# A change to a kernel

A Trainium2 kernel in Tile for eight cores. Each change is traced through the code before it is run; then its result is given, and at the end why.

## The inputs

From the reference program:

~~~python
kernel_name = 'mk_flamingo_gated_d1_seqx_r4_ea8c8d'
~~~

The reference program's inputs, by name, type and shape, before any split over the cores:

~~~text
x: bfloat16 [8, 256, 1024]
ctx_4096: bfloat16 [8, 256, 1024]
g_xattn: bfloat16 [1]
g_ffn: bfloat16 [1]
L0_ffn_rmsnorm_weight: bfloat16 [1024]
L0_ffn_Wg: bfloat16 [2752, 1024]
L0_ffn_Wu: bfloat16 [2752, 1024]
L0_ffn_Wd: bfloat16 [1024, 2752]
~~~

## The kernel

This version passes the check below.

~~~python
from contextlib import ExitStack
import itertools
import numpy as np
import concourse.bass as bass
from concourse import mybir
from concourse.libnrt import PhysicalAddress
from concourse.replica_groups import get_dma_mask_from_physical, logical_to_physical_core_id
BF = mybir.dt.bfloat16
F32 = mybir.dt.float32
F16 = mybir.dt.float16
ALU = mybir.AluOpType
ACTF = mybir.ActivationFunctionType
AX = mybir.AxisListType
ENG = mybir.EngineType
CORES = ("core_a", "core_b", "hbm")
GROUPS = [list(range(8))]
L, D, I = 256, 1024, 2752
RI = I // 8
LO = RI - 256
NB = 22
M16 = 1536.0
M32 = 12582912.0
def input_shard_spec():
    return {
        "x": (CORES, None, None),
        "ctx_4096": (CORES, None, None),
        "L0_ffn_Wg": (CORES, None),
        "L0_ffn_Wu": (CORES, None),
        "L0_ffn_Wd": (CORES, None),
    }
def _tables():
    t = np.arange(L)[:, None].astype(np.float64)
    k = np.arange(128)[None, :].astype(np.float64)
    fer = np.cos(2 * np.pi * k * t / 256) / 16
    fer[:, 0] = ((-1.0) ** np.arange(L)) / 16
    fei = -np.sin(2 * np.pi * k * t / 256) / 16
    fei[:, 0] = 0
    w = 2 * np.pi * (2 * k + 1) / 512
    for_ = np.cos(w * t) / 16
    foi = -np.sin(w * t) / 16
    forj, foij = for_.copy(), foi.copy()
    forj[255] -= for_.sum(0)
    foij[255] -= foi.sum(0)
    p = np.arange(L)[None, :].astype(np.float64)
    kk = np.arange(128)[:, None].astype(np.float64)
    ger = np.cos(2 * np.pi * kk * p / 256)
    ger[0] = 0.5 * ((-1.0) ** np.arange(L))
    gei = -np.sin(2 * np.pi * kk * p / 256)
    gei[0] = 0
    wo = 2 * np.pi * (2 * kk + 1) / 512
    gor = np.cos(wo * p)
    goi = -np.sin(wo * p)
    lin = np.full((L,), 1.0 / 512)
    lin[255] += 0.5
    two = lambda ms: [h for m in ms for h in (m[:128], m[128:])]
    fwd = np.concatenate(two((fer, fei, forj, foij, for_, foi)), axis=1)
    inv = np.concatenate([ger, gei, -gei, gor, goi, lin.reshape(2, 128).T], axis=1)
    return fwd.astype(np.float16), inv.astype(np.float16)
def kernel(tc, ins, outs):
    nc = tc.nc
    V, S, T, G = nc.vector, nc.scalar, nc.tensor, nc.gpsimd
    x, ctx = ins["x"], ins["ctx_4096"]
    wgd, wud, wdd = ins["L0_ffn_Wg"], ins["L0_ffn_Wu"], ins["L0_ffn_Wd"]
    out = outs[0]
    fwd_np, inv_np = _tables()
    fwd_d = nc.inline_tensor(fwd_np, name="dft_fwd")
    inv_d = nc.inline_tensor(inv_np, name="dft_inv")
    id16_d = nc.inline_tensor(np.eye(128, dtype=np.float16), name="id16")
    NR = (128, 128, LO)
    ws_d = [nc.dram_tensor(f"ws_d{k}", [2, 8 * NR[k]], F32) for k in range(3)]
    wsd_d = nc.dram_tensor("wsd_d", [D, 1], F32)
    with ExitStack() as es:
        consts = es.enter_context(tc.sbuf_pool(name="consts", bufs=1))
        ps = es.enter_context(tc.psum_pool(name="ps", bufs=1))
        def bank(tag, shape=(128, 512), dt=F32):
            return ps.tile(list(shape), dt, name=tag, bufs=2)
        ID = consts.tile([128, 128], F16, name="id16")
        wrm = consts.tile([128, D], BF, name="wrm")
        gv = consts.tile([128, 2], BF, name="gv")
        x1 = consts.tile([128, 2, D], F32, name="x1")
        qT = [[consts.tile([128, 4, 128], BF, name=f"qT{t}{h}") for h in range(2)] for t in range(2)]
        ln = consts.tile([128, 2, D], F16, name="ln")
        th = consts.tile([128, 2], F32, name="th")
        halfm = consts.tile([128, 2], F32, name="halfm")
        wsc = consts.tile([128, 8], F32, name="wsc")
        amx = consts.tile([128, 8], F32, name="amx")
        sq = consts.tile([128, 2], F32, name="sq")
        wsb = [consts.tile([128, 2, 1024], F32, name="wsb0"), None, None]
        snd = [consts.tile([128, 2, 8, NR[k]], BF, name=f"snd{k}") for k in range(3)]
        raws = [consts.tile([128, 2, D], BF, name=f"raw{k}", tag=f"raw{min(k, 1)}") for k in (0, 2)]
        raws = [raws[0], None, raws[1]]
        wtsA = es.enter_context(tc.sbuf_pool(name="wtsA", bufs=1, side="right"))
        wt0 = wtsA.tile([128, 8, 2, 8, 128], BF, name="wt0", tag="wt0")
        wts2 = tc.alloc_tile_pool(name="wts2", bufs=1, side="right")
        wt1 = wts2.tile([128, 8, 2, 8, 128], BF, name="wt1")
        wtl = wts2.tile([128, 16, 8 * LO], BF, name="wtl")
        wt01 = [wt0, wt1]
        attn = tc.alloc_tile_pool(name="attn", bufs=1)
        fwd = attn.tile([128, 12, 128], F16, name="fwd")
        inv_t = attn.tile([128, 5 * L + 2], F16, name="inv")
        inv = inv_t[:, 0:5 * L].rearrange("p (a b) -> p a b", a=5)
        linth = attn.tile([128, 2], F16, name="linth")
        xb = attn.tile([128, 2, D], BF, name="xb")
        cb = attn.tile([128, 2, D], BF, name="cb")
        FER, FEI, FORJ, FOIJ, FOR, FOI = [(fwd[:, 2 * i, :], fwd[:, 2 * i + 1, :]) for i in range(6)]
        GER, GEI, GEIN, GOR, GOI = range(5)
        for t in range(2):
            for h in range(2):
                (nc.sync if h == 0 else nc.scalar).dma_start(out=xb[:, t, 512 * h:512 * h + 512], in_=x[0, 128 * t:128 * t + 128, 512 * h:512 * h + 512])
        nc.sync.dma_start(out=cb[:, 0, :], in_=ctx[0, 0:128, :])
        nc.scalar.dma_start(out=fwd[:, 0:4, :], in_=fwd_d[:, 0:512].rearrange("p (a b) -> p a b", a=4))
        nc.sync.dma_start(out=cb[:, 1, :], in_=ctx[0, 128:256, :])
        nc.sync.dma_start(out=raws[0][:, 0, :], in_=wgd[0:128, :])
        nc.scalar.dma_start(out=gv[:, 0:1], in_=ins["g_xattn"][:].partition_broadcast(128))
        nc.scalar.dma_start(out=gv[:, 1:2], in_=ins["g_ffn"][:].partition_broadcast(128))
        nc.sync.dma_start(out=inv_t[:], in_=inv_d[:, :])
        nc.sync.dma_start(out=raws[0][:, 1, :], in_=wud[0:128, :])
        nc.sync.dma_start(out=ID[:], in_=id16_d[:, :])
        nc.sync.dma_start(out=fwd[:, 4:12, :], in_=fwd_d[:, 512:1536].rearrange("p (a b) -> p a b", a=8))
        nc.sync.dma_start(out=wrm[:], in_=ins["L0_ffn_rmsnorm_weight"][:].partition_broadcast(128))
        nc.sync.dma_start(out=raws[2][0:LO, 0, :], in_=wgd[256:RI, :])
        nc.sync.dma_start(out=raws[2][0:LO, 1, :], in_=wud[256:RI, :])
        G.memset(halfm[:], -0.5)
        wz = attn.tile([128, 512], BF, name="wz")
        G.memset(wz[:], 0.0)
        ms = es.enter_context(tc.manual_schedule(engines={ENG.PE, ENG.DVE, ENG.Activation, ENG.Pool}))
        wcm = tc.collective(replica_groups=GROUPS, shared_outs=[wt0[:], wt1[:], wtl[:]] + [w[:, :] for w in ws_d], sems=6, stream="w")
        cc = wcm.__enter__()
        def warm(n):
            pb = bank("pb")
            for _ in range(n):
                T.matmul(pb[:], lhsT=wz[:, 0:128], rhs=wz[:], start=True, stop=True)
        S.activation(th[:], halfm[:], ACTF.Tanh)
        warm(10)
        def absmax(k, g):
            n = NR[k]
            c = slice(2 * k + g, 2 * k + g + 1)
            V.tensor_reduce(amx[0:n, c], raws[k][0:n, g, :], AX.X, ALU.max, apply_absolute_value=True)
            V.tensor_scalar(wsc[0:n, c], amx[0:n, c], 1.0 / 127.0, 1e-8, ALU.mult, ALU.max)
            V.reciprocal(amx[0:n, c], wsc[0:n, c])
        def absmax0(g):
            c = slice(g, g + 1)
            V.tensor_reduce(amx[:, c], raws[0][:, g, :], AX.X, ALU.max, apply_absolute_value=True)
            yield
            V.tensor_scalar(wsc[:, c], amx[:, c], 1.0 / 127.0, 1e-8, ALU.mult, ALU.max)
            yield
            V.reciprocal(amx[:, c], wsc[:, c])
            yield
        def wquant(k, g, pool):
            n = NR[k]
            c = 2 * k + g
            wq = pool if isinstance(pool, bass.AP) else pool.tile([128, D], F16, name="wq", bufs=2)
            if (k, g) == (0, 0):
                G.tensor_scalar(wq[0:n, :], raws[k][0:n, g, :], amx[0:n, c:c + 1], M16, ALU.mult, ALU.add)
            else:
                S.activation(wq[0:n, :], raws[k][0:n, g, :], ACTF.Copy, bias=M16, scale=amx[0:n, c:c + 1])
            return wq
        def wtrans(k, wq):
            n = NR[k]
            pt = bank("pc", [128, 8, 128], F16)
            for d in range(8):
                T.transpose(pt[:, d, 0:n], wq[0:n, 128 * d:128 * d + 128], ID[0:n, 0:n])
            return pt
        def wevac(k, g, pt):
            S.activation(snd[k][:, g, :, :], pt[:, :, 0:NR[k]], ACTF.Copy, bias=-M16)
        def wsend_s(k):
            n = NR[k]
            for g in range(2):
                cc.remote_dma_broadcast_einops(ws_d[k][g:g + 1, :].rearrange("o (r n) -> (r n) o", n=n), wsc[0:n, 2 * k + g:2 * k + g + 1],
                                               remote_sem=cc.sems[3 + k], repeat="R c g -> S (R c) g")
            cc.wait_inc(cc.sems[3 + k], 32, acquire=[ws_d[k][:, :]])
            nc.sync.dma_start(out=wsb[k][:].rearrange("p g i -> p (g i)"),
                              in_=ws_d[k][:, :].rearrange("g i -> (g i)").partition_broadcast(128))
        def wsend(k):
            if k < 2:
                cc.remote_dma_broadcast_einops(wt01[k][:].rearrange("p r a b c -> p r (a b c)"), snd[k][:].rearrange("p a b c -> p (a b c)"),
                                               remote_sem=cc.sems[k], repeat="R p f -> S p R f")
            else:
                for g in range(2):
                    cc.remote_dma_broadcast_einops(wtl[:, 8 * g:8 * g + 8, :], snd[2][:, g, :, :],
                                                   remote_sem=cc.sems[2], repeat="R p b c -> S p b (R c)")
            cc.wait_inc(cc.sems[k], 16 if k < 2 else 32, acquire=[(wt01[k] if k < 2 else wtl)[:]])
        rot = itertools.cycle(("pa", "pd"))
        def dftmm(mat, src, cs):
            w = cs.stop - cs.start
            pb = bank(next(rot))
            for t in range(2):
                T.matmul(pb[:, 0:w], lhsT=mat[t], rhs=src[:, t, cs], start=(t == 0), stop=(t == 1))
            return pb[:, 0:w]
        ke = attn.tile([128, 2, D], F16, name="ke")
        uo = attn.tile([128, 2, D], F16, name="uo")
        qe = attn.tile([128, 2, D], F16, name="qe")
        xn = attn.tile([128, 2, D], F16, name="xn")
        aT = xn
        st1 = consts.tile([128, 2, 2, 6], F32, name="st1")
        mv1 = consts.tile([128, 2, 2], F32, name="mv1")
        rs1 = consts.tile([128, 2], F32, name="rs1")
        H2 = [slice(0, 512), slice(512, 1024)]
        CH = [slice(0, 512), slice(512, 1024)]
        def ln1(t):
            V.bn_aggr(mv1[:, t, :], st1[:, t, :, :].rearrange("p a b -> p (a b)"))
            yield
            V.tensor_scalar(rs1[:, t:t + 1], mv1[:, t, 1:2], 1e-5, None, ALU.add)
            G.tensor_tensor(rs1[:, t:t + 1], rs1[:, t:t + 1], halfm[:, 0:1], ALU.pow)
            yield
        def ln1s(t, h):
            V.bn_stats(st1[:, t, h, :], xb[:, t, 512 * h:512 * h + 512])
        l0, l1 = ln1(0), ln1(1)
        ln1s(0, 0)
        ln1s(0, 1)
        next(l0)
        ln1s(1, 0)
        next(l0)
        ln1s(1, 1)
        next(l1)
        next(l1)
        def kdft(c):
            for m, mat in enumerate((FER, FEI)):
                S.copy(ke[:, m, H2[c]], dftmm(mat, cb, H2[c]))
        pc4 = [attn.tile([128, 4, 512], F16, name=f"pc4{c}") for c in range(2)]
        def qdft(c):
            for m, mat in enumerate((FER, FEI)):
                S.copy(qe[:, m, H2[c]], dftmm(mat, xn, H2[c]))
        def outer(eng, out_, ab, bb, cols, m=slice(0, 2)):
            w = cols.stop - cols.start
            nm_ = m.stop - m.start
            eng.tensor_tensor(out_[:, 2 * m.start:2 * m.stop, cols].rearrange("p (m n) c -> p m n c", n=2),
                              ab[:, m, cols].unsqueeze(2).broadcast_to([128, nm_, 2, w]),
                              bb[:, :, cols].unsqueeze(1).broadcast_to([128, nm_, 2, w]), ALU.mult)
        def qprod(eng, c, cols):
            outer(eng, pc4[c], qe[:, :, H2[c]], ke[:, :, H2[c]], cols)
        def corr(jp):
            cp = bank("pb", [128, 2, L])
            for jj in range(2):
                j = 2 * jp + jj
                c, o = j // 4, 128 * (j % 4)
                for i, gi in enumerate((GER, GEIN, GEI, GER)):
                    T.matmul(cp[:, jj, :], lhsT=pc4[c][:, i, o:o + 128], rhs=inv[:, gi, :], start=(i == 0), stop=(i == 3))
            return cp
        tks = {}
        def tkA(j, co):
            m8 = attn.tile([128, 2, 16], F32, name="m8", bufs=2)
            for jj in range(2):
                V.max(m8[:, jj, 0:8], co[:, jj, :])
                yield
            tks[j] = [co, m8]
        def tkB(j):
            co, m8 = tks[j]
            nb = attn.tile([128, 2], F32, name="nb", bufs=2)
            e = attn.tile([128, 2, L], F16, name="e", bufs=2)
            mr = attn.tile([128, 2, L], F32, name="mr", bufs=2)
            V.tensor_scalar(nb[:], m8[:, :, 0], -2.0, None, ALU.mult)
            for jj in range(2):
                V.match_replace(mr[:, jj, :], m8[:, jj, 0:8], co[:, jj, :], -3.0e38)
            for jj in range(2):
                S.activation(e[:, jj, :], co[:, jj, :], ACTF.Exp, bias=nb[:, jj:jj + 1], scale=2.0)
            for jj in range(2):
                V.max(m8[:, jj, 8:16], mr[:, jj, :])
            tks[j].append(e)
        def tkC(j, eng):
            co, m8, e = tks[j]
            sm_ = attn.tile([128, 2], F32, name="sms", bufs=2)
            rc = attn.tile([128, 2], F32, name="rc", bufs=2)
            a = attn.tile([128, 2, L], F16, name="a", bufs=2)
            dg = attn.tile([128, 2, 128], F16, name="dg", bufs=2)
            for jj in range(2):
                V.scalar_tensor_tensor(a[:, jj, :], co[:, jj, :], m8[:, jj, 10:11], e[:, jj, :], ALU.is_ge, ALU.mult, accum_out=sm_[:, jj:jj + 1])
            V.reciprocal(rc[:], sm_[:])
            for jj in range(2):
                if eng is G:
                    G.tensor_scalar(dg[:, jj, :], IDT[:], rc[:, jj:jj + 1], 1.0, ALU.mult, ALU.mult)
                else:
                    eng.tensor_scalar(dg[:, jj, :], IDT[:], rc[:, jj:jj + 1], None, ALU.mult)
            tks[j] = (a, dg)
        def atr(j):
            a, dg = tks[j]
            pt = bank("pa", [128, 2, 2, 128])
            for jj in range(2):
                for h in range(2):
                    T.matmul(pt[:, h, jj, :], lhsT=a[:, jj, 128 * h:128 * h + 128], rhs=dg[:, jj, :], start=True, stop=True)
            S.copy(aT[:, :, 256 * j:256 * j + 256], pt[:].rearrange("p h j c -> p h (j c)"))
        def udft(c):
            for m, mat in enumerate((FORJ, FOIJ)):
                S.copy(uo[:, m, H2[c]], dftmm(mat, cb, H2[c]))
        AE = [attn.tile([128, 4, 512], F16, name="ae0")[:], qe[:].rearrange("p a (b c) -> p (a b) c", b=2)]
        PP = [attn.tile([128, 8, 512], F16, name=f"pp{c}")[:] for c in range(2)]
        def adft(j, h):
            c, cs = j // 2, slice(256 * (j % 2), 256 * (j % 2) + 256)
            pt = bank("pa", [128, 2, 256])
            for m in range(2):
                for t in range(2):
                    T.matmul(pt[:, m, :], lhsT=((FER, FEI), (FOR, FOI))[h][m][t], rhs=aT[:, t, 256 * j:256 * j + 256], start=(t == 0), stop=(t == 1))
            S.copy(AE[c][:, 2 * h:2 * h + 2, cs], pt[:])
        def aprod(eng, j, lo, hi):
            c = j // 2
            cols = slice(256 * (j % 2) + lo, 256 * (j % 2) + hi)
            ae, pp = AE[c], PP[c]
            outer(eng, pp[:, 0:4, :], ke[:, :, CH[c]], ae[:, 0:2, :], cols)
            outer(eng, pp[:, 4:8, :], uo[:, :, CH[c]], ae[:, 2:4, :], cols)
            eng.tensor_tensor(pp[:, 2::4, cols], pp[:, 2::4, cols], pp[:, 1::4, cols], ALU.subtract)
            eng.tensor_tensor(pp[:, 0::4, cols], pp[:, 0::4, cols], pp[:, 3::4, cols], ALU.add)
        st2 = consts.tile([128, 2, 2, 6], F32, name="st2")
        mv2 = consts.tile([128, 2, 2], F32, name="mv2")
        rr = consts.tile([128, 2], F32, name="rr")
        rr8 = consts.tile([128, 2], F32, name="rr8")
        nm = consts.tile([128, 2], F32, name="nm")
        mt = consts.tile([128, 2], F32, name="mt")
        dmy = consts.tile([128, 2], F32, name="dmy")
        iq = consts.tile([128, 2], F32, name="iq")
        pos = {}
        def oinit(c, tag):
            pos[c] = [bank(tag), bank(tag)]
            for t in range(2):
                T.matmul(pos[c][t][:], lhsT=ID[:], rhs=xb[:, t, CH[c]], start=True, stop=False)
                for i in range(2):
                    T.matmul(pos[c][t][:], lhsT=linth[:, i:i + 1].broadcast_to([128, 128]), rhs=cb[:, i, CH[c]], start=False, stop=False)
        def oinv(j):
            c, cs = j // 2, slice(256 * (j % 2), 256 * (j % 2) + 256)
            for t in range(2):
                for i, (gi, pi) in enumerate(((GEI, 2), (GOI, 6), (GER, 0), (GOR, 4))):
                    T.matmul(pos[c][t][:, cs], lhsT=inv[:, gi, 128 * t:128 * t + 128], rhs=PP[c][:, pi, cs], start=False, stop=(i == 3 and j % 2 == 1))
        def x1stats(t, q):
            V.bn_stats(st2[:, t, q, :], pos[q][t][:])
        def xnorm(t):
            V.tensor_scalar(xn[:, t, :], xb[:, t, :], mv1[:, t, 0:1], rs1[:, t:t + 1], ALU.subtract, ALU.mult)
        kdft(0)
        xnorm(0)
        xnorm(1)
        qdft(0)
        wq0 = []
        for _ in absmax0(0):
            pass
        wq0.append(wquant(0, 0, attn))
        su_ = absmax0(1)
        qprod(V, 0, slice(0, 256))
        qprod(V, 0, slice(256, 512))
        next(su_)
        kdft(1)
        qdft(1)
        rot = itertools.repeat("pa")
        co0 = corr(0)
        S.activation(th[:], gv[:], ACTF.Tanh)
        G.tensor_scalar(linth[:], inv_t[:, 5 * L:5 * L + 2], th[:, 0:1], 1.0, ALU.mult, ALU.mult)
        IDT = attn.tile([128, 128], F16, name="idt")
        G.tensor_scalar(IDT[:], ID[:], th[:, 0:1], 1.0, ALU.mult, ALU.mult)
        ta = tkA(0, co0)
        next(ta)
        next(su_)
        next(ta)
        next(su_)
        for _ in ta:
            pass
        wq0.append(wquant(0, 1, attn))
        wsend_s(0)
        qprod(G, 1, slice(192, 512))
        co1 = corr(1)
        tkB(0)
        pts = [wtrans(0, wq0[0])]
        udft(0)
        pts.append(wtrans(0, wq0[1]))
        wevac(0, 0, pts[0])
        wevac(0, 1, pts[1])
        for _ in tkA(1, co1):
            pass
        tkC(0, G)
        qprod(V, 1, slice(0, 192))
        wsend(0)
        oinit(0, "pd")
        co2 = corr(2)
        tkB(1)
        atr(0)
        for _ in tkA(2, co2):
            pass
        tkC(1, G)
        udft(1)
        adft(0, 0)
        co3 = corr(3)
        adft(0, 1)
        tkB(2)
        aprod(G, 0, 0, 256)
        atr(1)
        for _ in tkA(3, co3):
            pass
        tkC(2, G)
        adft(1, 0)
        adft(1, 1)
        tkB(3)
        oinit(1, "pc")
        tkC(3, V)
        atr(2)
        adft(2, 0)
        adft(2, 1)
        atr(3)
        aprod(V, 1, 0, 256)
        oinv(0)
        adft(3, 0)
        adft(3, 1)
        aprod(G, 2, 192, 256)
        aprod(V, 2, 0, 192)
        oinv(1)
        S.activation(dmy[:], th[:], ACTF.Silu)
        for t in range(2):
            S.copy(x1[:, t, CH[0]], pos[0][t][:])
        aprod(G, 3, 208, 256)
        aprod(V, 3, 0, 208)
        oinv(2)
        oinv(3)
        warm(14)
        pos2 = pos[1]
        def lnq(t):
            c = slice(t, t + 1)
            V.tensor_reduce(mt[:, c], ln[:, t, :], AX.X, ALU.max, apply_absolute_value=True)
            V.reciprocal(iq[:, c], mt[:, c])
            V.tensor_scalar(iq[:, c], iq[:, c], 127.0, rr8[:, c], ALU.mult, ALU.min)
            V.tensor_scalar(ln[:, t, :], ln[:, t, :], iq[:, c], M16, ALU.mult, ALU.add)
        def qtrans(t):
            pt = [bank("pb" if t else "pc", [128, 8, 128], F16) for h in range(2)]
            for d in range(8):
                T.transpose(pt[d // 4][:, d % 4, :], ln[:, t, 128 * d:128 * d + 128], ID[:])
            for h in range(2):
                S.activation(qT[t][h][:], pt[h][:, 0:4, :], ACTF.Copy, bias=-M16)
        def agg(t):
            c = slice(t, t + 1)
            V.bn_aggr(mv2[:, t, :], st2[:, t, :, :].rearrange("p a b -> p (a b)"))
            V.tensor_scalar(nm[:, c], mv2[:, t, 0:1], -1.0, None, ALU.mult)
            V.tensor_scalar(rr[:, c], mv2[:, t, 1:2], 1.0 + 1e-6, 1e-11, ALU.mult, ALU.add)
            G.tensor_tensor(rr[:, c], rr[:, c], halfm[:, 0:1], ALU.pow)
            G.tensor_scalar(rr8[:, c], rr[:, c], 1e8, 1.0, ALU.mult, ALU.mult)
        for t in range(2):
            x1stats(t, 0)
        x1stats(0, 1)
        agg(0)
        S.copy(x1[:, 0, 512:1024], pos2[0][:])
        S.activation(ln[:, 0, 0:512], x1[:, 0, 0:512], ACTF.Identity, bias=nm[:, 0:1])
        S.copy(x1[:, 1, 512:1024], pos2[1][:])
        V.scalar_tensor_tensor(ln[:, 0, 512:1024], x1[:, 0, 512:1024], mv2[:, 0, 0:1], wrm[:, 512:1024], ALU.subtract, ALU.mult)
        V.tensor_tensor(ln[:, 0, 0:512], ln[:, 0, 0:512], wrm[:, 0:512], ALU.mult)
        lnq(0)
        x1stats(1, 1)
        agg(1)
        qtrans(0)
        S.activation(ln[:, 1, :], x1[:, 1, :], ACTF.Identity, bias=nm[:, 1:2])
        attn.release()
        ffn = es.enter_context(tc.sbuf_pool(name="ffn", bufs=1, reuse_waits="tile"))
        wsb[2] = ffn.tile([128, 2, 8 * LO], F32, name="wsbl")
        wsb[1] = ffn.tile([128, 2, 1024], F32, name="wsb1")
        hb = ffn.tile([128, 2, I], F16, name="hb")
        q2T = ffn.tile([128, 2, NB, 128], BF, name="q2T")
        rawd = ffn.tile([128, I], BF, name="rawd")
        wdq = ffn.tile([128, I], F16, name="wdq")
        sndd = ffn.tile([128, NB, 128], BF, name="sndd")
        wdtB = ffn.tile([128, 8, 6, 128], BF, name="wdtB")
        mxp = ffn.tile([128, 2, 6], F32, name="mxp")
        m2 = ffn.tile([128, 2], F32, name="m2")
        s2 = ffn.tile([128, 2], F32, name="s2")
        i2 = ffn.tile([128, 2], F32, name="i2")
        dax = ffn.tile([128, 4], F32, name="dax")
        raws[1] = consts.tile([128, 2, D], BF, name="raw1b", tag="raw0")
        nc.sync.dma_start(out=raws[1][:, 0, :], in_=wgd[128:256, :])
        nc.sync.dma_start(out=raws[1][:, 1, :], in_=wud[128:256, :])
        nc.sync.dma_start(out=rawd[:], in_=wdd[:, :])
        G.memset(sndd[64:128, NB - 1, :], 0.0)
        def gmm(k, t, o, w, g):
            pb = bank("pd" if g else "pa")
            for d in range(8):
                if k < 2:
                    T.matmul(pb[:, 0:w].rearrange("p (r c) -> p r c", c=128), lhsT=qT[t][d // 4][:, d % 4, :],
                             rhs=wt01[k][:, o // 128:(o + w) // 128, g, d, :], start=(d == 0), stop=(d == 7))
                else:
                    T.matmul(pb[:, 0:w], lhsT=qT[t][d // 4][:, d % 4, :], rhs=wtl[:, 8 * g + d, o:o + w], start=(d == 0), stop=(d == 7))
            return pb
        BASE = (0, 1024, 2048)
        CI = {(0, 0): 0, (0, 512): 1, (1, 0): 2, (1, 512): 3, (2, 0): 4, (2, 352): 5}
        def gact(k, t, o, w, pg):
            gs = ffn.tile([128, 512], F32, name="gs", bufs=2)
            sg = ffn.tile([128, 512], F32, name="sg", bufs=2)
            V.scalar_tensor_tensor(gs[:, 0:w], pg[:, 0:w], sq[:, t:t + 1], wsb[k][:, 0, o:o + w], ALU.mult, ALU.mult)
            S.activation(sg[:, 0:w], gs[:, 0:w], ACTF.Silu)
            G.tensor_tensor(sg[:, 0:w], sg[:, 0:w], wsb[k][:, 1, o:o + w], ALU.mult)
            return sg
        def uact(k, t, o, w, pu, sg):
            hs = hb[:, t, BASE[k] + o:BASE[k] + o + w]
            V.scalar_tensor_tensor(hs, pu[:, 0:w], sq[:, t:t + 1], sg[:, 0:w], ALU.mult, ALU.mult)
            V.tensor_reduce(mxp[:, t, CI[(k, o)]:CI[(k, o)] + 1], hs, AX.X, ALU.max, apply_absolute_value=True)
        dsrc = rawd[:].rearrange("p (r c) -> p r c", r=8)
        def wd_absmax(k):
            V.tensor_reduce(dax[:, k:k + 1], rawd[:, (0, 1024, 2048)[k]:(1024, 2048, I)[k]], AX.X, ALU.max, apply_absolute_value=True)
        def wd_scale():
            V.tensor_reduce(amx[:, 6:7], dax[:, 0:3], AX.X, ALU.max)
            V.tensor_scalar(wsc[:, 6:7], amx[:, 6:7], 1.0 / 127.0, 1e-8, ALU.mult, ALU.max)
            V.reciprocal(amx[:, 6:7], wsc[:, 6:7])
        def wd_quant(k):
            n = NR[k]
            V.tensor_scalar(wdq[:, 1024 * k:1024 * k + 8 * n].rearrange("p (r c) -> p r c", r=8),
                            dsrc[:, :, 128 * k:128 * k + n], amx[:, 6:7], M16, ALU.mult, ALU.add)
        def tr22(src, j0, dst):
            nj = min(8, NB - j0)
            pt = bank("pb" if j0 == 8 else "pc", [128, 8, 128], F16)
            for j in range(nj):
                n = 128 if j0 + j < 21 else 64
                T.transpose(pt[0:n, j, :], src[:, 128 * (j0 + j):128 * (j0 + j) + n], ID[:])
            if j0 + nj == NB:
                S.activation(dst[:, j0:NB - 1, :], pt[:, 0:nj - 1, :], ACTF.Copy, bias=-M16)
                S.activation(dst[0:64, NB - 1, :], pt[0:64, nj - 1, :], ACTF.Copy, bias=-M16)
            else:
                S.activation(dst[:, j0:j0 + nj, :], pt[:, 0:nj, :], ACTF.Copy, bias=-M16)
        def q2quant(t):
            c = slice(t, t + 1)
            V.tensor_reduce(m2[:, c], mxp[:, t, :], AX.X, ALU.max)
            V.tensor_scalar(s2[:, c], m2[:, c], 1.0 / 127.0, 1e-8, ALU.mult, ALU.max)
            V.reciprocal(i2[:, c], s2[:, c])
            for a, b in ((0, 1024), (1024, 2048), (2048, I)):
                V.tensor_scalar(hb[:, t, a:b], hb[:, t, a:b], i2[:, c], M16, ALU.mult, ALU.add)
        def q2trans(t):
            for j0 in (0, 8, 16):
                tr22(hb[:, t, :], j0, q2T[:, t, :, :])
        st = {}
        def sqs():
            V.tensor_tensor(sq[:], mt[:], rr[:], ALU.mult)
            V.tensor_scalar(sq[:], sq[:], 1.0 / 127.0, 1e-8, ALU.mult, ALU.max)
        def after(n):
            if n == 0:
                st["wq2"] = []
                for g in range(2):
                    absmax(2, g)
                    st["wq2"].append(wquant(2, g, ffn))
                wsend_s(2)
                V.tensor_tensor(ln[:, 1, :], ln[:, 1, :], wrm[:], ALU.mult)
                lnq(1)
                sqs()
                pts = [wtrans(2, st["wq2"][g]) for g in range(2)]
                for g in range(2):
                    wevac(2, g, pts[g])
                wsend(2)
                qtrans(1)
                st["wq1"] = []
                for g in range(2):
                    absmax(1, g)
                    st["wq1"].append(wquant(1, g, wdq[:, 1024 * g:1024 * g + 1024]))
                wsend_s(1)
            if n == 2:
                pts = [wtrans(1, st["wq1"][g]) for g in range(2)]
                for g in range(2):
                    wevac(1, g, pts[g])
                wsend(1)
            if n in (1, 2, 3):
                wd_absmax(n - 1)
            if n == 3:
                wd_scale()
            if n == 4:
                for k in range(3):
                    wd_quant(k)
            if n == 5:
                tr22(wdq[:], 0, sndd)
            if n == 6:
                tr22(wdq[:], 8, sndd)
            if n == 7:
                tr22(wdq[:], 16, sndd)
                wcm.__exit__(None, None, None)
                wdtA = st["wdtA"] = wtsA.tile([128, 8, 16, 128], BF, name="wdtA", tag="wt0")
                with tc.collective(replica_groups=GROUPS, shared_outs=[wdtA[:], wdtB[:], wsd_d[:, :]], sems=3, stream="w") as cd:
                    cd.remote_dma_broadcast_einops(wsd_d[:, :], wsc[:, 6:7], remote_sem=cd.sems[1], repeat="R p f -> S (R p) f")
                    cd.remote_dma_broadcast_einops(wdtA[:].rearrange("p r b c -> p r (b c)"),
                                                   sndd[:, 0:16, :].rearrange("p b c -> p (b c)"), remote_sem=cd.sems[0], repeat="R p f -> S p R f")
                    cd.remote_dma_broadcast_einops(wdtB[:].rearrange("p r b c -> p r (b c)"),
                                                   sndd[:, 16:22, :].rearrange("p b c -> p (b c)"), remote_sem=cd.sems[2], repeat="R p f -> S p R f")
                    cd.wait_inc(cd.sems[1], 16, acquire=[wsd_d[:, :]])
                    cd.wait_inc(cd.sems[0], 16, acquire=[wdtA[:]])
                    cd.wait_inc(cd.sems[2], 16, acquire=[wdtB[:]])
            if n == 9:
                q2quant(0)
            if n == 10:
                q2trans(0)
        units = [(k, t, o, w) for k, t in ((0, 0), (0, 1), (2, 0), (2, 1), (1, 0), (1, 1))
                 for o, w in (((0, 512), (512, 512)) if k < 2 else ((0, 352), (352, 352)))]
        pend = None
        for n, (k, t, o, w) in enumerate(units):
            pg = gmm(k, t, o, w, 0)
            if n == 0:
                pu = gmm(k, t, o, w, 1)
                after(0)
            sg = gact(k, t, o, w, pg)
            if pend:
                uact(*pend)
            if 0 < n < 4:
                after(n)
            if n:
                pu = gmm(k, t, o, w, 1)
            pend = (k, t, o, w, pu, sg)
            if n in (9, 11):
                uact(*pend)
                pend = None
            if n >= 4:
                after(n)
        wts2.release()
        wdtA = st["wdtA"]
        tail = es.enter_context(tc.sbuf_pool(name="tail", bufs=1, side="right"))
        wsd_bc = tail.tile([128, D], F32, name="wsd_bc")
        nc.sync.dma_start(out=wsd_bc[:], in_=wsd_d[:, :].rearrange("d o -> (d o)").partition_broadcast(128))
        q2quant(1)
        V.tensor_scalar(wsd_bc[:], wsd_bc[:], th[:, 1:2], None, ALU.mult)
        GRP = [(0, 0, 512), (0, 512, 512), (1, 0, 512), (1, 512, 256), (1, 768, 256)]
        ob = tail.tile([128, 2, D], BF, name="ob")
        gat = [tail.tile([128, 8, w], BF, name=f"gat{i}") for i, (t, o, w) in enumerate(GRP)]
        with tc.collective(replica_groups=GROUPS, shared_outs=[g[:] for g in gat], sems=len(GRP), stream="o") as co:
            for i, (t, o, w) in enumerate(GRP):
                hs = slice(o, o + w)
                po = bank("pd" if i % 2 else "pa")
                r0, r1 = o // 128, (o + w) // 128
                for j in range(NB):
                    n = 128 if j < 21 else 64
                    rhs = wdtA[0:n, r0:r1, j, :] if j < 16 else wdtB[0:n, r0:r1, j - 16, :]
                    T.matmul(po[:, 0:w].rearrange("p (r c) -> p r c", c=128), lhsT=q2T[0:n, t, j, :], rhs=rhs, start=(j == 0), stop=(j == NB - 1))
                if i == 0:
                    q2trans(1)
                y = tail.tile([128, 512], F32, name="yo", bufs=2)
                V.scalar_tensor_tensor(y[:, 0:w], po[:, 0:w], s2[:, t:t + 1], wsd_bc[:, hs], ALU.mult, ALU.mult)
                V.tensor_tensor(ob[:, t, hs], y[:, 0:w], x1[:, t, hs], ALU.add)
            for arm in tc.SwitchCoreId([ENG.Pool, ENG.SP]):
                rank = arm.logical % 8
                root = logical_to_physical_core_id(arm.logical - rank, arm.node_id_4, trn_type="TRN2")
                pa = PhysicalAddress.from_phys(root)
                if rank == 0:
                    co.wait_entry_barrier(synchronizes=[g[:] for g in gat])
                for i, (t, o, w) in enumerate(GRP):
                    if rank:
                        co.remote_dma(gat[i][:, rank, :], ob[:, t, o:o + w], remote_sem=co.sems[i], pid=pa.pnc, routing_id=pa.rid,
                                      dma_engine_mask=get_dma_mask_from_physical(arm.pa.phys, root))
                    else:
                        nc.sync.dma_start(out=out[0, 128 * t:128 * t + 128, o:o + w], in_=ob[:, t, o:o + w])
                        total = sum(bin(get_dma_mask_from_physical(logical_to_physical_core_id(arm.logical + r, arm.node_id_4, trn_type="TRN2"), root)).count("1")
                                    for r in range(1, 8))
                        co.wait_inc(co.sems[i], total, acquire=[gat[i][:]])
                        nc.sync.dma_start(out=out[1:8, 128 * t:128 * t + 128, o:o + w].rearrange("b p c -> p b c"), in_=gat[i][:, 1:8, :])
~~~

## The check

Each version is built for the chip and then run in the instruction-level simulator with its race detector on. The run must end, and the outputs must be finite and agree with the reference within bounds. A version can fail by a data race, a semaphore race, a deadlock, NaN or inf, wrong values, a read of memory that it has not written, or a refusal by the build. The simulator fills memory that was never written with NaN and refuses most reads of bytes that still belong to an earlier tile. Tile gives a tile its slot at its first write; tiles of one tag take their slots in the order in which the code first writes them, while other ready work may be reordered; a deadlock over slots is found when the kernel is built. The race detector takes semaphore waits and drains, with what follows from them, as order. Queue order serves between TensorE's matmuls and transposes, except in the row-tile case below; on another engine it does not order a compute instruction's write after an earlier compute instruction's read, whatever the distance. It also counts as data races, when nothing orders them, two engines on one PSUM bank and 32-partition quadrant, reads included; two matmuls from different row tiles of one tiling mode into one bank and quadrant; and two Pool instructions in which different Q7 cores both read or both write the same 16 partitions, the cores being counted from each operand's start partition. A wait on an engine's compute instruction covers its earlier compute instructions. Most reads of SBUF or PSUM bytes last written under another tensor's name are refused, padding included.

## Change 1, to the kernel above

~~~diff
--- before.py
+++ after.py
@@ -244,7 +244,7 @@
                 V.max(m8[:, jj, 0:8], co[:, jj, :])
                 yield
             tks[j] = [co, m8]
-        def tkB(j):
+        def tkB(j, hook=None):
             co, m8 = tks[j]
             nb = attn.tile([128, 2], F32, name="nb", bufs=2)
             e = attn.tile([128, 2, L], F16, name="e", bufs=2)
@@ -252,19 +252,24 @@
             V.tensor_scalar(nb[:], m8[:, :, 0], -2.0, None, ALU.mult)
             for jj in range(2):
                 V.match_replace(mr[:, jj, :], m8[:, jj, 0:8], co[:, jj, :], -3.0e38)
+                if hook and jj == 0:
+                    hook()
             for jj in range(2):
                 S.activation(e[:, jj, :], co[:, jj, :], ACTF.Exp, bias=nb[:, jj:jj + 1], scale=2.0)
             for jj in range(2):
                 V.max(m8[:, jj, 8:16], mr[:, jj, :])
             tks[j].append(e)
-        def tkC(j, eng):
+        def tkC(j):
             co, m8, e = tks[j]
             sm_ = attn.tile([128, 2], F32, name="sms", bufs=2)
+            a = attn.tile([128, 2, L], F16, name="a", bufs=2)
+            for jj in range(2):
+                V.scalar_tensor_tensor(a[:, jj, :], co[:, jj, :], m8[:, jj, 10:11], e[:, jj, :], ALU.is_ge, ALU.mult, accum_out=sm_[:, jj:jj + 1])
+            tks[j] = (a, sm_)
+        def tkD(j, eng):
+            a, sm_ = tks[j]
             rc = attn.tile([128, 2], F32, name="rc", bufs=2)
-            a = attn.tile([128, 2, L], F16, name="a", bufs=2)
             dg = attn.tile([128, 2, 128], F16, name="dg", bufs=2)
-            for jj in range(2):
-                V.scalar_tensor_tensor(a[:, jj, :], co[:, jj, :], m8[:, jj, 10:11], e[:, jj, :], ALU.is_ge, ALU.mult, accum_out=sm_[:, jj:jj + 1])
             V.reciprocal(rc[:], sm_[:])
             for jj in range(2):
                 if eng is G:
@@ -291,12 +296,16 @@
                 for t in range(2):
                     T.matmul(pt[:, m, :], lhsT=((FER, FEI), (FOR, FOI))[h][m][t], rhs=aT[:, t, 256 * j:256 * j + 256], start=(t == 0), stop=(t == 1))
             S.copy(AE[c][:, 2 * h:2 * h + 2, cs], pt[:])
-        def aprod(eng, j, lo, hi):
+        def aprod(eng, j, lo, hi, parts=(0, 1, 2)):
             c = j // 2
             cols = slice(256 * (j % 2) + lo, 256 * (j % 2) + hi)
             ae, pp = AE[c], PP[c]
-            outer(eng, pp[:, 0:4, :], ke[:, :, CH[c]], ae[:, 0:2, :], cols)
-            outer(eng, pp[:, 4:8, :], uo[:, :, CH[c]], ae[:, 2:4, :], cols)
+            if 0 in parts:
+                outer(eng, pp[:, 0:4, :], ke[:, :, CH[c]], ae[:, 0:2, :], cols)
+            if 1 in parts:
+                outer(eng, pp[:, 4:8, :], uo[:, :, CH[c]], ae[:, 2:4, :], cols)
+            if 2 not in parts:
+                return
             eng.tensor_tensor(pp[:, 2::4, cols], pp[:, 2::4, cols], pp[:, 1::4, cols], ALU.subtract)
             eng.tensor_tensor(pp[:, 0::4, cols], pp[:, 0::4, cols], pp[:, 3::4, cols], ALU.add)
         st2 = consts.tile([128, 2, 2, 6], F32, name="st2")
@@ -308,9 +317,10 @@
         dmy = consts.tile([128, 2], F32, name="dmy")
         iq = consts.tile([128, 2], F32, name="iq")
         pos = {}
-        def oinit(c, tag):
-            pos[c] = [bank(tag), bank(tag)]
-            for t in range(2):
+        def oinit(c, tag, ts=(0, 1)):
+            if c not in pos:
+                pos[c] = [bank(tag), bank(tag)]
+            for t in ts:
                 T.matmul(pos[c][t][:], lhsT=ID[:], rhs=xb[:, t, CH[c]], start=True, stop=False)
                 for i in range(2):
                     T.matmul(pos[c][t][:], lhsT=linth[:, i:i + 1].broadcast_to([128, 128]), rhs=cb[:, i, CH[c]], start=False, stop=False)
@@ -320,7 +330,7 @@
                 for i, (gi, pi) in enumerate(((GEI, 2), (GOI, 6), (GER, 0), (GOR, 4))):
                     T.matmul(pos[c][t][:, cs], lhsT=inv[:, gi, 128 * t:128 * t + 128], rhs=PP[c][:, pi, cs], start=False, stop=(i == 3 and j % 2 == 1))
         def x1stats(t, q):
-            V.bn_stats(st2[:, t, q, :], pos[q][t][:])
+            V.bn_stats(st2[:, t, q, :], x1[:, 1, 0:512] if (t, q) == (1, 0) else pos[q][t][:])
         def xnorm(t):
             V.tensor_scalar(xn[:, t, :], xb[:, t, :], mv1[:, t, 0:1], rs1[:, t:t + 1], ALU.subtract, ALU.mult)
         kdft(0)
@@ -362,8 +372,9 @@
         wevac(0, 1, pts[1])
         for _ in tkA(1, co1):
             pass
-        tkC(0, G)
+        tkC(0)
         qprod(V, 1, slice(0, 192))
+        tkD(0, G)
         wsend(0)
         oinit(0, "pd")
         co2 = corr(2)
@@ -371,40 +382,44 @@
         atr(0)
         for _ in tkA(2, co2):
             pass
-        tkC(1, G)
+        tkC(1)
         udft(1)
         adft(0, 0)
         co3 = corr(3)
+        tkB(2, lambda: tkD(1, G))
+        atr(1)
         adft(0, 1)
-        tkB(2)
         aprod(G, 0, 0, 256)
-        atr(1)
         for _ in tkA(3, co3):
             pass
-        tkC(2, G)
+        tkC(2)
         adft(1, 0)
         adft(1, 1)
-        tkB(3)
-        oinit(1, "pc")
-        tkC(3, V)
+        oinit(1, "pc", (0,))
+        tkB(3, lambda: tkD(2, V))
         atr(2)
+        aprod(V, 1, 0, 256, (0,))
+        tkC(3)
+        tkD(3, V)
         adft(2, 0)
         adft(2, 1)
+        oinit(1, "pc", (1,))
         atr(3)
-        aprod(V, 1, 0, 256)
+        aprod(V, 1, 0, 256, (1, 2))
         oinv(0)
         adft(3, 0)
         adft(3, 1)
-        aprod(G, 2, 192, 256)
-        aprod(V, 2, 0, 192)
+        aprod(G, 2, 208, 256)
+        aprod(V, 2, 0, 208)
         oinv(1)
         S.activation(dmy[:], th[:], ACTF.Silu)
+        aprod(G, 3, 224, 256)
+        aprod(V, 3, 0, 224)
+        oinv(2)
+        oinv(3)
+        x1stats(0, 0)
         for t in range(2):
             S.copy(x1[:, t, CH[0]], pos[0][t][:])
-        aprod(G, 3, 208, 256)
-        aprod(V, 3, 0, 208)
-        oinv(2)
-        oinv(3)
         warm(14)
         pos2 = pos[1]
         def lnq(t):
@@ -412,7 +427,8 @@
             V.tensor_reduce(mt[:, c], ln[:, t, :], AX.X, ALU.max, apply_absolute_value=True)
             V.reciprocal(iq[:, c], mt[:, c])
             V.tensor_scalar(iq[:, c], iq[:, c], 127.0, rr8[:, c], ALU.mult, ALU.min)
-            V.tensor_scalar(ln[:, t, :], ln[:, t, :], iq[:, c], M16, ALU.mult, ALU.add)
+            for h in range(2):
+                V.tensor_scalar(ln[:, t, H2[h]], ln[:, t, H2[h]], iq[:, c], M16, ALU.mult, ALU.add)
         def qtrans(t):
             pt = [bank("pb" if t else "pc", [128, 8, 128], F16) for h in range(2)]
             for d in range(8):
@@ -426,17 +442,16 @@
             V.tensor_scalar(rr[:, c], mv2[:, t, 1:2], 1.0 + 1e-6, 1e-11, ALU.mult, ALU.add)
             G.tensor_tensor(rr[:, c], rr[:, c], halfm[:, 0:1], ALU.pow)
             G.tensor_scalar(rr8[:, c], rr[:, c], 1e8, 1.0, ALU.mult, ALU.mult)
-        for t in range(2):
-            x1stats(t, 0)
         x1stats(0, 1)
         agg(0)
+        S.activation(ln[:, 0, 0:512], x1[:, 0, 0:512], ACTF.Identity, bias=nm[:, 0:1])
+        V.scalar_tensor_tensor(ln[:, 0, 512:1024], pos2[0][:], mv2[:, 0, 0:1], wrm[:, 512:1024], ALU.subtract, ALU.mult)
         S.copy(x1[:, 0, 512:1024], pos2[0][:])
-        S.activation(ln[:, 0, 0:512], x1[:, 0, 0:512], ACTF.Identity, bias=nm[:, 0:1])
-        S.copy(x1[:, 1, 512:1024], pos2[1][:])
-        V.scalar_tensor_tensor(ln[:, 0, 512:1024], x1[:, 0, 512:1024], mv2[:, 0, 0:1], wrm[:, 512:1024], ALU.subtract, ALU.mult)
         V.tensor_tensor(ln[:, 0, 0:512], ln[:, 0, 0:512], wrm[:, 0:512], ALU.mult)
         lnq(0)
+        x1stats(1, 0)
         x1stats(1, 1)
+        S.copy(x1[:, 1, 512:1024], pos2[1][:])
         agg(1)
         qtrans(0)
         S.activation(ln[:, 1, :], x1[:, 1, :], ACTF.Identity, bias=nm[:, 1:2])
~~~

### Trace

1. Hunks, in order.
 - `tkB` gains `hook`, called after the first `match_replace`.
 - `tkC` keeps the two `scalar_tensor_tensor`. `tkD` takes the reciprocal and `dg`. Tags: `sms`, `a`, `rc`, `dg`, bufs 2 each.
 - `aprod` gains `parts`.
 - `oinit` gains `ts`, so tag `pc` is filled in two goes.
 - `x1stats(1, 0)` reads `x1[:, 1, 0:512]`.
 - The attention sequence is reordered. The Pool splits move from 192 to 208 (j=2) and from 208 to 224 (j=3).
 - The `S.copy` of `pos[0]` moves behind `oinv(3)`, with `x1stats(0,0)` in front.
 - `lnq` writes its result in two halves.
 - The LN2 head is reordered, and its second half reads `pos2[0]` in PSUM.

2. Tuple shapes in `tks`. `tkA` stores `[co, m8]`, `tkB` appends `e`, `tkC` unpacks three and stores `(a, sm_)`, `tkD` unpacks two and stores `(a, dg)`, and `atr` unpacks that. Calls for j=0: tkA, tkB, tkC, tkD, atr. For j=1: `tkC(1)`, then `tkB(2, lambda: tkD(1, G))`, then `atr(1)`. For j=2: `tkC(2)`, then `tkB(3, lambda: tkD(2, V))`, then `atr(2)`. For j=3: `tkC(3)`, `tkD(3, V)`, then `atr(3)`. Every call finds its form; the lambdas carry constants, so no late binding.

3. Do the double-buffered SBUF slots still turn over? PE, DVE, Activation and Pool follow code order under `manual_schedule`.
 - `dg(2)` takes the slot of `dg(0)`, read by `atr(0)`, which is earlier on PE. `dg(3)` takes that of `dg(1)`, read by `atr(1)`, which precedes `adft(0, 1)`.
 - `a(2)` follows `atr(0)`; `a(3)` in `tkC(3)` follows `atr(1)`.
 - `sms(2)` needs the reciprocal of `tkD(0)`; `sms(3)` needs that of `tkD(1)`, which runs inside `tkB(2)`. Both stand earlier on DVE. The order is also carried by waits: `a(3)` waits for `atr(1)`, which waits for `dg(1)` on Pool, which waits for the reciprocal.
 - `rc(2)` and `rc(3)` replace ones read by Pool in `dg(0)` and `dg(1)`, both earlier.
 - `m8(3)`, `e(3)`, `mr(3)` replace j=1 tiles, last read in or before `tkC(1)`, which precedes `tkB(2)`.
 Each needed release stands earlier in the code.

4. Could the hooks close a cycle across engines? For `tkB(2)`: DVE runs nb(2), mr(2) jj=0, reciprocal(1), mr(2) jj=1, then max. Pool runs `dg(1)` on reciprocal(1). PE runs `atr(1)` after `corr(3)`. Activation runs Exp(2) twice, then the copy of `atr(1)`, then that of `adft(0, 1)`. Exp(2) needs nb(2) and `co2` only. `corr(3)` needs the `pb` slot of `co1`, whose last reader is `tkC(1)`, ahead of `tkB(2)` on DVE. No edge runs backwards.
 For `tkB(3)`: DVE runs nb(3), mr jj=0, reciprocal(2), two `dg(2)`, mr jj=1, max, max, part 0 of `aprod(V, 1, ...)`, `tkC(3)`, `tkD(3)`. Part 0 needs the copy of `adft(1, 0)`, whose PE work is ahead of `atr(2)` and needs only the `atr(1)` copy. Activation has the `adft(1, 0)` and `adft(1, 1)` copies ahead of Exp(3). Exp(3) needs nb(3), the first DVE item. `atr(2)` needs `dg(2)`, ahead of the part-0 product. Acyclic.

5. Tag `pa`: users in PE order from udft(1) to adft(3,1) are udft(1) twice, adft(0,0), atr(1), adft(0,1), adft(1,0), adft(1,1), atr(2), adft(2,0), adft(2,1), atr(3), adft(3,0), adft(3,1). Each is emptied by an Activation copy in the same sequence, with Exp in between, and Exp(3) was placed above. Two slots suffice.

6. Tag `pc`: both `pos[1]` tiles come from one `bank(tag), bank(tag)` call, but `pos[1][1]` is first written by `oinit(1, "pc", (1,))`. Does another `pc` tile get written between? The users are pts[0], pts[1], pos[1][0], pos[1][1], then `qtrans(0)`. In between only `pa` is taken, so first-write order equals code order. `oinit(1, "pc", (1,))` skips allocation through `if c not in pos`. Its `start=True` matmul clears the bits of its own bank only: the Trainium skill's PSUM page gives a zero region of one 2 KiB bank over the written quadrants. `oinv(2)` and `oinv(3)` come later, so no partial sum is wiped.

7. `aprod` splitting. `aprod(V, 1, 0, 256, (0,))` writes pp planes 0:4 at columns 256:512 of chunk 0; parts 1 and 2 later write planes 4:8 and combine. `oinv(1)` follows both. Inputs: `ke`, `uo` chunk 0 from `udft(0)`, AE[0] from `adft(1, 0)` for part 0 and `adft(1, 1)` for part 1. Complete.
 Split coverage: j=2 has Pool 208:256 and DVE 0:208; j=3 has Pool 224:256 and DVE 0:224. All 256 columns are written once. Pool operands start at partition 0 in every one, so the Q7 cores keep their own partitions.

8. `adft(0, 1)` now after `atr(1)`: it reads aT columns 0:256, while `atr(1)` writes 256:512 of `aT`. Disjoint values; `aprod(G, 0, 0, 256)` still follows `adft(0, 1)`.

9. `pos[0]` evacuation. `oinv(1)` finishes the chunk; then `x1stats(0, 0)` reads `pos[0][0]` on DVE and `S.copy` reads both tiles. Do DVE and Activation meet in one bank? Reads collide too by the PSUM page, but Tile orders two engines on the same bank of one tensor. `x1stats(1, 0)` now reads SBUF `x1[:, 1, 0:512]`, written under that name by the t=1 copy before it in the code; fp32 to fp32, so values agree. The `pd` slots are next wanted by `gmm`, later.

10. LN2 head. st2 for t=0 is filled by `x1stats(0, 0)` and `x1stats(0, 1)` before `agg(0)`; for t=1 both calls precede `agg(1)`. The new operand:
 `V.scalar_tensor_tensor(ln[:, 0, 512:1024], pos2[0][:], mv2[:, 0, 0:1], wrm[:, 512:1024], ...)`
 It has one PSUM tensor (fp32), one SBUF tensor and a pointer scalar, and writes SBUF. The Trainium skill's PSUM page allows one PSUM tensor input for VectorE, so it is legal. `pos2[0]` was closed by `oinv(3)` and holds the values `x1` would. The `S.copy` of `pos2[0]` comes after it and is ordered through the bank. `x1[:, 0, 512:1024]` is no longer read there; its next reader is the last add, after the copy. `x1[:, 1, 512:1024]` is copied before `S.activation(ln[:, 1, :], ...)`.

11. `qtrans(0)` wants two `pc` slots: readers of `pos[1]` are bn_stats, the new instruction and the two copies, all ahead of it. Activation holds the copies before the qT copies. No cycle.

12. `lnq` halves: `H2` covers 0:512 and 512:1024, in place and elementwise with equal offsets. `iq` depends on the maximum over all 1024 columns, so the reduce is finished before either write. `qtrans` and `sqs` see the same numbers.

13. `wsend(0)` keeps its place behind the two `dg(0)` instructions, and collectives, semaphores and counts are untouched. `warm(14)` takes the `pb` slot of `co2`, read last in `tkC(2)`. No tile was added, so space is unchanged.

14. Weighing: no fault found. The riskiest new access is the DVE read of `pos2[0]` beside the Activation copy; it closes because `S.copy(x1[:, 0, 512:1024], pos2[0][:])` stands after it in code order and Tile orders same-bank accesses of two engines. The next riskiest is the hook inside `tkB`, closed by the acyclic order of step 4. A pass is forecast.

Verdict before the run: it passes the check (chance of passing: 91 in 100).

### Result

The version passed the check.

## Why change 1 passed

A near version read memory that it had not written, or went out of bounds:

~~~text
concourse.bass_interp.WorkerFailure: Worker process crashed during simulation: 2 (exit code 1), 3 (exit code 1), 5 (exit code 1), 6 (exit code 1), 7 (exit code 1), 8 (exit code 1)
Worker 2 raised RuntimeError: Attempt to read data for sbuf tensor ae0_195 (id: 45) accessed memory that's uninitialized
(The other workers' errors are in this exception's `raised`, and on stderr.)
~~~

From that version to this one:

~~~diff
--- before.py
+++ after.py
@@ -83,5 +83,4 @@
         th = consts.tile([128, 2], F32, name="th")
         halfm = consts.tile([128, 2], F32, name="halfm")
-        c127 = consts.tile([128, 1], F32, name="c127")
         wsc = consts.tile([128, 8], F32, name="wsc")
         amx = consts.tile([128, 8], F32, name="amx")
@@ -123,5 +122,4 @@
         nc.sync.dma_start(out=raws[2][0:LO, 1, :], in_=wud[256:RI, :])
         G.memset(halfm[:], -0.5)
-        G.memset(c127[:], 127.0)
         wz = attn.tile([128, 512], BF, name="wz")
         G.memset(wz[:], 0.0)
@@ -390,7 +388,7 @@
         co3 = corr(3)
         tkB(2, lambda: tkD(1, G))
-        aprod(G, 0, 0, 256)
         atr(1)
         adft(0, 1)
+        aprod(G, 0, 0, 256)
         for _ in tkA(3, co3):
             pass
@@ -428,5 +426,6 @@
             c = slice(t, t + 1)
             V.tensor_reduce(mt[:, c], ln[:, t, :], AX.X, ALU.max, apply_absolute_value=True)
-            V.scalar_tensor_tensor(iq[:, c], c127[:], mt[:, c], rr8[:, c], ALU.divide, ALU.min)
+            V.reciprocal(iq[:, c], mt[:, c])
+            V.tensor_scalar(iq[:, c], iq[:, c], 127.0, rr8[:, c], ALU.mult, ALU.min)
             for h in range(2):
                 V.tensor_scalar(ln[:, t, H2[h]], ln[:, t, H2[h]], iq[:, c], M16, ALU.mult, ALU.add)
~~~

The easiest place to break was the moved `atr(1)` and `adft(0, 1)` beside the Pool product. `aprod(G, 0, 0, 256)` runs all three parts. Its second `outer` reads `ae[:, 2:4, :]` at columns 0:256. Those bytes come only from `adft(0, 1)`, through `S.copy(AE[c][:, 2 * h:2 * h + 2, cs], pt[:])` with h=1; `adft(0, 0)` fills planes 0:2 only. The passing version writes `adft(0, 1)` and then `aprod(G, 0, 0, 256)`.

The near version called `aprod(G, 0, 0, 256)` ahead of `atr(1)` and `adft(0, 1)`. There the read of planes 2:4 stood before any write of them in code order, so Tile had no earlier write to wait for. AE[0] is the tile named `ae0`, and the message names `ae0_195` as read while uninitialized; that second `outer` is the only read of `ae0` that the near order puts ahead of its write, since planes 0:2 were already filled by `adft(0, 0)`.

The rule comes from the task's check: memory never written may as a rule not be read. The message shows it applied. Before the change, `adft(0, 1)` also stood ahead of the product.

The split `aprod(V, 1, 0, 256, (0,))` keeps the same rule: part 0 needs only planes 0:2 from `adft(1, 0)`, and parts 1 and 2 follow `adft(1, 1)`. The new DVE read of `pos2[0]` follows `oinv(3)` and precedes the Activation copy of that bank.

On a chip. No chip run of this version is shown, and a pass in the simulator leaves that open.

The trace in hindsight. The forecast was right. Step 8 decided it: it states that `aprod(G, 0, 0, 256)` still follows `adft(0, 1)`, the exact order the near version lacked. Step 7 applies the same test to the split product for j=1. One clause of step 4 is false: Exp(2) does not need nb(2) and `co2` only. Both `match_replace` calls of `tkB(2)` stand before it in the code and read the same `co2` bank from DVE, so Tile makes Exp(2) wait for them too, and Exp(3) likewise waits for those of `tkB(3)`. They and the hooked instructions between them need only earlier Activation work, so the order stays acyclic. The slot counts hold when recounted: `warm(14)` reuses the `pb` slot of `co2`, and `pos[1]` follows the two `pts` tiles on `pc`. Step 9 rests on Tile ordering two engines on one bank; the pass agrees with that in the simulator. The pass also settles the acyclic order argued in step 4. Step 14 ranked the `pos2[0]` read as riskiest, while the near run failed at the place of step 8.

To carry over. When calls that fill parts of one tile are moved among their consumers, list for each consumer which planes and columns it reads, and check that the call writing each of them stands earlier in the code.
